# A change to a kernel

A Trainium2 kernel in raw Bass. Each change is traced through the code before it is run; then its result is given, and at the end why.

## The inputs

From the reference program:

~~~python
kernel_name = 'mk_gnn_resnorm_d2_gnn_r8_07e23e'
~~~

The reference program's inputs, by name, type and shape:

~~~text
x: float32 [6250, 128]
src: int32 [100000]
dst: int32 [100000]
edge_attr_16: float32 [100000, 16]
L0_gnn_Wl: float32 [3, 128, 128]
L0_gnn_bl: float32 [3, 128]
L0_gnn_Wr: float32 [3, 128, 128]
L1_gnn_Wf: float32 [128, 272]
L1_gnn_bf: float32 [128]
L1_gnn_Ws: float32 [128, 272]
L1_gnn_bs: float32 [128]
L1_gnn_bn_gamma: float32 [128]
L1_gnn_bn_beta: float32 [128]
L1_gnn_ln_gamma: float32 [128]
L1_gnn_ln_beta: float32 [128]
~~~

## The kernel

This version passes the check below. Parts that the changes do not touch are left out, as marked.

~~~python
import concourse.bass as bass
from concourse import mybir
from concourse.alu_op_type import AluOpType as ALU
from contextlib import ExitStack
P = 128
N = 6250
E = 100000
F = 128
ED = 16
NW = -(-N // P)
NP = NW * P
NT = -(-E // P)
EP = NT * P
G = 4
UB = 16
GB = UB // G
NS = -(-(NT + NW - 1) // UB) * UB
NG = NS // G
NC = -(-NS // P)
CW = 7
NCH = NW // CW
FA = F + 1
PAD = 1 << 20
EPS = 1e-5
assert NW == CW * NCH and EP == P * NT
def build_gnn(nc, x, xT, src, dst, ea, eaT, w0, bl, blT, w1, we, b1, bn, out):
    f32, i32, bf16 = mybir.dt.float32, mybir.dt.int32, mybir.dt.bfloat16
    ACT = mybir.ActivationFunctionType
    X = mybir.AxisListType.X
    ctx = ExitStack()
    with ctx:
        def sb(name, shape, dt=f32):
            return ctx.enter_context(nc.sbuf_tensor(name, shape, dt))
        def sem(name):
            return ctx.enter_context(nc.semaphore(name))
        def dram(name, shape, dt=f32):
            return nc.dram_tensor(name, shape, dt).ap()
        def every_partition(row, n):
            return bass.AP(row.tensor, row.offset, [[0, P], [1, n]])
        y_dram = dram("y_dram", (NP, F))
        q_dram = dram("q_dram", (NP, 2 * F))
        dst_sorted = dram("dst_sorted", (NT, P), i32)
        src_sorted = dram("src_sorted", (NT, P), i32)
        eaT_sorted = dram("eaT_sorted", (ED, EP))
        regs_dram = dram("regs_dram", (3, NC * P), i32)
        fb_dst = dram("fb_dst", (EP, 1), i32)
        fb_src = dram("fb_src", (EP, 1), i32)
        fb_ea = dram("fb_ea", (EP, ED))
        x_sb = sb("x_sb", [P, NW * F])
        acc = sb("acc", [P, NW * FA])
        pq = sb("pq", [P, NW * 2 * F])
        r_off = NW * F
        res = pq[:, r_off:2 * r_off]
        dlo = sb("dlo", [P, NC * P])
        srcs = sb("srcs", [P, NC * P], i32)
        regs = sb("regs", [1, 3 * NC * P], i32)
        xT_sb = acc[:, 0:NW * F]
        zero = sb("zero", [P, 1])
        iota = sb("iota", [P, P])
        ident = sb("ident", [P, P])
        ones = sb("ones", [P, P])
        mask = sb("mask", [P, P])
        w0_sb = sb("w0_sb", [P, 3, 2 * F])
        w1_sb = sb("w1_sb", [P, 4 * F])
        we_sb = sb("we_sb", [ED, 2 * F])
        blT_sb = sb("blT_sb", [P, 3])
        bl2 = sb("bl2", [P, F])
        b1_sb = sb("b1_sb", [P, 2 * F])
        bn_sb = sb("bn_sb", [P, 4, F])
        inv = sb("inv", [P, NW])
        cnt = sb("cnt", [P, NW])
        gath = sb("gath", [P, UB, 2 * F])
        msg = gath[:, :, 0:FA]
        qg = gath[:, :, :].rearrange("p (g t) f -> p g t f", t=G)
        idx = sb("idx", [P, UB], i32)
# ... lines 76 to 78 left out
        Y_STAGE, Q_STAGE = 1792, 1792
        oh4 = work[:, 3584:4096].rearrange("p (u f) -> p u f", f=P)
        tmp = work[:, 3584:4480].rearrange("p (u f) -> p u f", f=F)
        tmp2 = work[:, 4480:5376].rearrange("p (u f) -> p u f", f=F)
        x1c = work[:, 5376:6272].rearrange("p (u f) -> p u f", f=F)
        oh = work[:, 0:2048].rearrange("p (g t f) -> p g t f", g=GB, t=G)
        ohT = work[:, 2048:3072].rearrange("p (g t f) -> p g t f", g=2, t=G)
        pre = work[:, 3072:5120].rearrange("p (g t f) -> p g t f", g=2, t=G)
        lg = work[:, 5120:7168].rearrange("p (g t f) -> p g t f", g=2, t=G)
        sg = work[:, 7168:7680].rearrange("p (t f) -> p t f", t=G)
        sp_ = work[:, 7680:8192].rearrange("p (t f) -> p t f", t=G)
        mm = work[:, 8192:9216].rearrange("p (g t f) -> p g t f", g=2, t=G)
        ea_sb = sb("ea_sb", [ED, UB, P])
        mean = sb("mean", [P, F])
        bscale = sb("bscale", [P, F])
        small = sb("small", [P, 4, F])
        st6 = sb("st6", [P, CW, 6])
        mv = sb("mv", [P, CW, 2])
        ve = sb("ve", [P, CW])
        rs = sb("rs", [P, CW])
        rt = sb("rt", [P, CW])
        nm = sb("nm", [P, CW])
# ... lines 101 to 107 left out
        def part(n, dt=f32):
            v = pq[:, at[0]:at[0] + n]
            at[0] += n
            return v if dt == f32 else v.bitcast(dt)
        d_nat = part(NT + 1, i32)
        d_f = part(NT + 1)
        junk = part(NT)
        d_win = work[:, 5376:5376 + NT // 2].bitcast(bf16)
        d_rows = part(NC * P, i32)
        s_rows = part(NC * P, i32)
        d_rowsf = part(NC * P)
        s_rowsf = part(NC * P)
        assert at[0] <= r_off
        NB = NW + 1
        sch = sb("sch", [P, 20, 52])
        schi = sb("schi", [P, 4, 52], i32)
        kcol = sb("kcol", [P, NC])
        tki = sb("tki", [P, NC], i32)
        tabf = sb("tabf", [P, 3, NC])
        tabi = sb("tabi", [P, 3, NC], i32)
        flag = sb("flag", [P, 1], i32)
        tri = sb("tri", [P, P])
        fd = sb("fd", [P, 1], i32)
# ... lines 131 to 138 left out
        ps = ctx.enter_context(nc.psum_tensor("ps", [P, 8, 512], f32))
        ps_prod = ps[:, 0:4, :].rearrange("p b (h f) -> p (b h) f", h=2)
        ps_tr = ps[:, 4:8, :].rearrange("p b (h f) -> p (b h) f", h=4)
        ps_pre = ps[:, 0:4, :].rearrange("p (g b) (h f) -> p g (b h) f", g=2, h=2)
        ps_ohT = ps[:, 4:6, :].rearrange("p g (t f) -> p g t f", t=G)
        ps_agg = ps[:, 6:8, :].rearrange("p g (t f) -> p g t f", t=G)
        names = """const loads dnat w0_in xT_first xT_rest y_written products dve cnt S
            tki tab tab_back idx_given idx_sorted ea_sorted rows rowsf rows_tr dlo_ready srcs_ready
            fl f_onehot f_rank f_pos f_scattered f_done
            idx_ready onehots tiles_added tiles_summed h_ready h_transposed h_copied
            prod_act prod_dve var_z rs_z coef_z x1_ready x1_tr x1_copied x1_prod p_done q_staged q_written x_kept acc_clear
            qi oh1 oh_tr oh_copied pre_ready added absd expd logd diffd sigd spd msgd agg
            agg_added bn_sum bn_sq sq_ready sq_used cen_ready bv_var bv_rs
            passed y_free q_free o_free f_free h_scaled var_a rs_a coef_a normed_a a_used var_b rs_b coef_b o_ready o_written ones_col"""
        s = {n: sem("s_" + n) for n in names.split()}
        s_msg = [sem(f"s_msg{u}") for u in range(UB)]
        s_qg = [sem(f"s_qg{g}") for g in range(GB)]
        s_ea = [sem(f"s_ea{g}") for g in range(GB)]
        LOADS = 8
        FROM_ONE = ("products", "prod_act", "prod_dve", "h_copied", "x1_copied", "x1_prod", "h_transposed", "x1_tr", "x_kept", "o_ready", "spd", "msgd", "diffd", "y_free", "o_free", "f_free")
        block = ctx.enter_context(nc.Block())
        def alone(engine):
            engine.sem_inc(s["passed"], 1)
        PAIRS = [(0, 1), (2, 3), (4, 5), (6,)]
        QUADS = [(0, 1, 2, 3), (4, 5, 6)]
        XT_PARTS = [(0, 2), (2, NCH)]
        P_BANKS = (0, 1, 6, 7)
        def y_staged(slot, w=0, n=CW):
            return work[:, bass.ds(slot * (CW * F) + (Y_STAGE + w * F), n * F)].rearrange("p (u f) -> p u f", f=F)
        def q_staged(slot, w=0, n=CW):
            return work[:, bass.ds(slot * (CW * 2 * F) + (Q_STAGE + w * 2 * F), n * 2 * F)]\
                .rearrange("p (u f) -> p u f", f=2 * F)
        def chunk(t, it, n):
            return t[:, bass.ds(it * (CW * n), CW * n)].rearrange("p (u f) -> p u f", f=n)
        @block.sync
        def _(sp):
# ... lines 175 to 182 left out
            for part_, (c0, c1) in zip(("xT_first", "xT_rest"), XT_PARTS):
                sp.dma_start(xT_sb[:, c0 * CW * P:c1 * CW * P], xT[:, c0 * CW * P:c1 * CW * P]).then_inc(s[part_], 16)
            d2 = dst[0:EP].rearrange("(t e) -> t e", e=P)
            s2 = src[0:EP].rearrange("(t e) -> t e", e=P)
            sp.dma_start(dst_sorted, d2).then_inc(s["idx_given"], 16)
            sp.dma_start(src_sorted, s2).then_inc(s["idx_given"], 16)
            with sp.Fori(0, NCH) as it:
                sp.wait_ge(s["prod_act"], (it + 1) * 2 + 1)
                sp.dma_start(y_dram[bass.ds(it * (CW * P), CW * P), :].rearrange("(u p) f -> p u f", p=P),
                             y_staged(it % 2)).then_inc(s["y_written"], 16)
                sp.wait_ge(s["y_written"], (it + 1) * 16)
                sp.sem_inc(s["y_free"], 1)
            sp.wait_ge(s["tki"], 1)
            unsorted = sp.value_load(flag[0:1, 0:1], min_val=0, max_val=P)
            with sp.If(unsorted > 0):
                with sp.Fori(0, NT) as t:
                    sp.wait_ge(s["f_free"], t + 1)
                    with nc.allow_non_contiguous_dma(reason="a column of indices"):
                        sp.dma_start(fd[:, :], dst[bass.ds(t * P, P)].rearrange("(e o) -> e o", o=1)).then_inc(s["fl"], 16)
# ... lines 202 to 207 left out
                with nc.allow_non_contiguous_dma(reason="edge attributes transposed"):
                    for h in range(2):
                        sp.dma_start(eaT_sorted[:, h * EP // 2:(h + 1) * EP // 2],
                                     fb_ea[h * EP // 2:(h + 1) * EP // 2, :].rearrange("e k -> k e"))\
                            .then_inc(s["ea_sorted"], 16)
            sp.wait_ge(s["tab"], 1)
            with nc.allow_non_contiguous_dma(reason="the schedule, transposed"):
# ... lines 215 to 218 left out
            with sp.If(unsorted < 1):
                sp.wait_ge(s["rows"], 2 * NC * 16)
                for h in range(2):
                    sp.dma_start(eaT_sorted[:, h * EP // 2:(h + 1) * EP // 2],
                                 eaT[:, h * EP // 2:(h + 1) * EP // 2]).then_inc(s["ea_sorted"], 16)
            with sp.Fori(0, 2) as layer:
                with sp.Fori(0, NCH) as it:
                    sp.wait_ge(s["prod_act"], ((layer + 1) * NCH + it + 1) * 2 + 1)
                    sp.wait_ge(s["prod_dve"], ((layer + 1) * NCH + it + 1) * 2 + 1)
                    sp.dma_start(y_dram[bass.ds(it * (CW * P), CW * P), :].rearrange("(u p) f -> p u f", p=P),
                                 y_staged(it % 2)).then_inc(s["y_written"], 16)
                    sp.wait_ge(s["y_written"], ((layer + 1) * NCH + it + 1) * 16)
                    sp.sem_inc(s["y_free"], 1)
            with sp.Fori(0, NCH) as it:
                sp.wait_ge(s["q_staged"], (it + 1) * 4 + 2)
                sp.dma_start(q_dram[bass.ds(it * (CW * P), CW * P), :].rearrange("(u p) f -> p u f", p=P),
                             q_staged(it % 2)).then_inc(s["q_written"], 16)
                sp.wait_ge(s["q_written"], (it + 1) * 16)
                sp.sem_inc(s["q_free"], 1)
            sp.wait_ge(s["ea_sorted"], 32)
            tile_regs = [sp.alloc_register(f"sp_tile{u}") for u in range(UB)]
            with sp.Fori(0, NG // GB) as m:
                sp.reg_load(tile_regs, regs[0:1, bass.ds(m * UB + 2 * NC * P, UB)])
                cols = [sp.snap(r, min_val=0, max_val=EP - P) for r in tile_regs]
                for g in range(GB):
                    sp.wait_ge(s["pre_ready"], m * GB + g + 1)
                    alone(sp)
                    for t in range(G):
                        sp.dma_start(ea_sb[:, g * G + t, :], eaT_sorted[:, bass.ds(cols[g * G + t], P)])\
                            .then_inc(s_ea[g], 16)
            full = N // P // CW * CW
            with sp.Fori(0, NCH - 1) as it:
                sp.wait_ge(s["o_ready"], it + 1 + 1)
                sp.dma_start(out[bass.ds(it * (CW * P), CW * P), :].rearrange("(u p) f -> p u f", p=P), hr)\
                    .then_inc(s["o_written"], 16)
                sp.wait_ge(s["o_written"], (it + 1) * 16)
                sp.sem_inc(s["o_free"], 1)
            sp.wait_ge(s["o_ready"], NCH + 1)
            last = (NCH - 1) * CW * P
            nfull = (N - last) // P
# ... lines 259 to 264 left out
        def _(pool):
# ... lines 266 to 271 left out
            gp.iota(iota[:, :], pattern=[[1, P]], base=0, channel_multiplier=0,
                    allow_small_or_imprecise_dtypes=True).then_inc(s["const"], 1)
            gp.iota(kcol[:, :], pattern=[[P, NC]], base=0, channel_multiplier=1,
                    allow_small_or_imprecise_dtypes=True).then_inc(s["const"], 1)
            pool.wait_ge(s["const"], 6)
            gp.affine_select(out=ident[:, :], in_=ident[:, :], compare_op=ALU.not_equal, fill=1.0, base=0,
# ... lines 278 to 293 left out
                    pool.sem_inc(s["f_free"], 1)
# ... lines 295 to 300 left out
            def sage_gathers(layer):
                pool.wait_ge(s["y_written"], (layer + 1) * (NCH * 16))
                alone(pool)
                with pool.Fori(0, NS // UB) as it:
                    for half in range(2):
                        pool.wait_ge(s["idx_ready"], layer * (2 * NS // UB) + it * 2 + half + 1)
                        alone(pool)
                        for u in range(half * UB // 2, (half + 1) * UB // 2):
                            pool.indirect_dma_start(
                                msg[:, u, 0:F], None, y_dram,
                                bass.IndirectOffsetOnAxis(ap=idx[:, u:u + 1], axis=0)).then_inc(s_msg[u], 16)
# ... lines 312 to 316 left out
                gp.tensor_copy(chunk(x_sb, it, F), x1c).then_inc(s["x_kept"], 1)
# ... lines 318 to 344 left out
        def _(pe):
# ... lines 346 to 377 left out
            def sage_sums(layer):
                with pe.Fori(0, NS // UB) as it:
                    for u in range(UB):
                        step = layer * NS + it * UB + u
                        pe.wait_ge(s_msg[u], layer * (NS // UB * 16) + (it + 1) * 16)
                        pe.wait_ge(s["onehots"], step + 1)
                        pe.wait_ge(s["tiles_added"], step + 1)
                        te.matmul(ps[:, u % 4, 0:FA], lhsT=oh4[:, u % 4, :], rhs=msg[:, u, :],
                                  start=True, stop=True).then_inc(s["tiles_summed"], 1)
            def sage_layer(layer):
                sage_sums(layer)
                pe.wait_ge(s["tiles_added"], (layer + 1) * NS + 4)
                alone(pe)
                with pe.Fori(0, NCH) as it:
                    c = layer * NCH + it
                    for k, wins in enumerate(QUADS):
                        pe.wait_ge(s["h_ready"], c * CW + wins[-1] + 1)
                        pe.wait_ge(s["h_copied"], c * 2 + 1)
                        for u in wins:
                            last = te.transpose(ps_tr[:, u, :], hr[:, u, :], ident[:, :])
                        last.then_inc(s["h_transposed"], 1)
                    for b, wins in enumerate(PAIRS):
                        pe.wait_ge(s["h_copied"], c * 2 + b // 2 + 1 + 1)
                        pe.wait_ge(s["prod_dve"] if b % 2 else s["prod_act"], (c + NCH) * 2 + 1)
                        for u in wins:
                            last = te.matmul(ps_prod[:, u, :], lhsT=hT[:, u, :],
                                             rhs=w0_sb[:, bass.ds(layer + 1, 1), :].rearrange("p a n -> p (a n)"),
                                             start=True, stop=True)
                        last.then_inc(s["products"], 1)
            with pe.Fori(0, 2) as layer:
                sage_layer(layer)
            sage_sums(2)
            pe.wait_ge(s["tiles_added"], 3 * NS + 4)
            with pe.Fori(0, NCH) as it:
                pe.wait_ge(s["x1_ready"], it + 1)
                pe.wait_ge(s["x1_copied"], it * 2 + 1)
                for wins in QUADS:
                    for u in wins:
                        last = te.transpose(ps_tr[:, u, :], x1c[:, u, :], ident[:, :])
                    last.then_inc(s["x1_tr"], 1)
                for b, wins in enumerate(PAIRS):
                    pe.wait_ge(s["x1_copied"], it * 2 + b // 2 + 1 + 1)
                    pe.wait_ge(s["p_done"], it * 4 + b + 1)
                    pe.wait_ge(s["q_staged"], it * 4 + b + 1)
                    for h in range(2):
                        for u in wins:
                            last = te.matmul(ps[:, 2 + b % 2 if h else P_BANKS[b], u % 2 * 2 * F:(u % 2 + 1) * 2 * F],
                                             lhsT=hT[:, u, :],
                                             rhs=w1_sb[:, h * 2 * F:(h + 1) * 2 * F], start=True, stop=True)
                    last.then_inc(s["x1_prod"], 1)
            pe.wait_ge(s["p_done"], NCH * 4 + 4)
            pe.wait_ge(s["q_staged"], NCH * 4 + 2)
            w_regs = [pe.alloc_register(f"pe_w{u}") for u in range(UB)]
            def load_windows(first):
                pe.reg_load(w_regs, regs[0:1, bass.ds(first + NC * P, UB)])
                return [pe.snap(r, min_val=0, max_val=(NW - 1) * 2 * F) for r in w_regs]
            def ok(g):
                return not isinstance(g, int) or 0 <= g < NG
            def conv_step(j, slot, m, wins, shift):
                g = j - 1
                if ok(g):
                    pe.wait_ge(s["oh_copied"], g + 3)
                    pe.wait_ge(s_ea[(slot - 1) % GB], ((g // GB if isinstance(g, int) else m - (1 if slot == 0 else 0)) + 1) * 64)
                    pe.wait_ge(s["added"], g + 3)
                    for t in range(G):
                        o = ps_pre[:, (slot - 1) % 2, t, :]
                        te.matmul(o, lhsT=ohT[:, (slot - 1) % 2, t, :],
                                  rhs=pq[:, bass.ds(wins[(slot - shift) * G + t], 2 * F)],
                                  start=True, stop=False)
                        last = te.matmul(o, lhsT=ea_sb[:, (slot - 1) % GB * G + t, :], rhs=we_sb[:, :],
                                         start=False, stop=True)
                    last.then_inc(s["pre_ready"], 1)
                if ok(j):
                    pe.wait_ge(s["oh1"], j + 1)
                    pe.wait_ge(s["oh_copied"], j + 1)
                    for t in range(G):
                        last = te.transpose(ps_ohT[:, slot % 2, t, :], oh[:, slot, t, :], ident[:, :])
                    last.then_inc(s["oh_tr"], 1)
                g = j - 3
                if ok(g):
                    pe.wait_ge(s["msgd"], g + 1 + 1)
                    pe.wait_ge(s["agg_added"], g * G + G)
                    for t in range(G):
# ... lines 461 to 471 left out
            for j in range(NG, NG + GB):
                conv_step(j, j % GB, NG // GB, wins, 0)
            pe.wait_ge(s["agg_added"], NS + 8)
            a3 = acc[:, :].rearrange("p (w f) -> p w f", f=FA)
            for w in range(0, NW, 4):
# ... lines 477 to 487 left out
        def _(act):
# ... lines 489 to 493 left out
            act.dma_start(w1_sb[:, :], w1).then_inc(s["loads"], 16)
            act.dma_start(we_sb[:, :], we).then_inc(s["loads"], 16)
            half = NW // 2 * P
            xv = x.rearrange("(w p) f -> p w f", p=P)
# ... lines 498 to 500 left out
            def first_products(it):
                act.wait_ge(s["products"], (it + 1) * 4 + 1)
                sc.copy(y_staged(it % 2), ps_prod[:, 0:CW, 0:F]).then_inc(s["prod_act"], 2)
                sc.copy(chunk(res, it, F), ps_prod[:, 0:CW, F:2 * F]).then_inc(s["prod_dve"], 2)
            first_products(0)
            with act.Fori(1, NCH) as it:
                act.wait_ge(s["y_free"], it)
                first_products(it)
            act.wait_ge(s["rows_tr"], 1)
            act.wait_ge(s["loads"], LOADS * 16)
            sc.copy(dlo[:, :], ps_tr[:, 0:NC, :].rearrange("p c e -> p (c e)")).then_inc(s["dlo_ready"], 1)
            act.wait_ge(s["srcs_ready"], 1)
            def sage_indices(layer):
                with act.Fori(0, NS // UB) as it:
                    for half in range(2):
                        at_ = it * UB + half * (UB // 2)
                        act.wait_ge(s["tiles_summed"], layer * NS + at_ + UB // 2)
                        sc.copy(idx[:, half * UB // 2:(half + 1) * UB // 2], srcs[:, bass.ds(at_, UB // 2)])\
                            .then_inc(s["idx_ready"], 1)
            with act.Fori(0, 2) as layer:
                sage_indices(layer)
                with act.Fori(0, NCH) as it:
                    c = layer * NCH + it
                    act.wait_ge(s["products"], (c + NCH) * 4 + 1)
                    for k, wins in enumerate(QUADS):
                        act.wait_ge(s["h_transposed"], c * 2 + k + 1 + 1)
                        alone(act)
                        sc.activation(hT[:, wins[0]:wins[-1] + 1, :], ps_tr[:, wins[0]:wins[-1] + 1, :], ACT.Relu,
                                      bias=blT_sb[:, bass.ds(layer, 1)]).then_inc(s["h_copied"], 1)
                    act.wait_ge(s["y_free"], c + NCH)
                    for b in (0, 2):
                        act.wait_ge(s["products"], (c + NCH) * 4 + b + 1 + 1)
                        w, n = PAIRS[b][0], len(PAIRS[b])
                        sc.copy(y_staged(it % 2, w, n), ps_prod[:, w:w + n, 0:F])
                        sc.copy(res[:, bass.ds(it * (CW * F) + w * F, n * F)].rearrange("p (u f) -> p u f", f=F),
                                ps_prod[:, w:w + n, F:2 * F]).then_inc(s["prod_act"], 1)
            sage_indices(2)
            act.preload_act_table_set("natural_log_exp_and_others")
            def inverse_deviation(k, n, ve_, rs_, used):
                act.wait_ge(s["var_" + k], n + 1)
                if not isinstance(n, int) or n > 0:
                    act.wait_ge(s[used[0]], n + used[1])
                sc.activation(rs_[:, :], ve_[:, :], ACT.Ln).then_inc(s["rs_" + k], 1)
                act.wait_ge(s["rs_" + k], n * 2 + 1)
                sc.activation(rs_[:, :], rs_[:, :], ACT.Exp, scale=-0.5).then_inc(s["rs_" + k], 1)
            def apply_norm(out_, in_, rs_, nm_):
                for u in range(CW):
                    last = sc.activation(out_[:, u, :], in_[:, u, :], ACT.Identity, bias=nm_[:, u:u + 1],
                                         scale=rs_[:, u:u + 1])
                return last
            def norm_x1(it):
                inverse_deviation("z", it, ve, rs, ("x1_ready", 0))
                act.wait_ge(s["coef_z"], it + 1)
                act.wait_ge(s["x_kept"], it + 1)
                act.wait_ge(s["x1_tr"], it * 2 + 1)
                apply_norm(x1c, hr, rs, nm).then_inc(s["x1_ready"], 1)
            def copy_q(it, last):
                act.wait_ge(s["x1_prod"], it * 4 + 1)
                for k, wins in enumerate(QUADS):
                    act.wait_ge(s["x1_tr"], it * 2 + k + 1 + 1)
                    sc.copy(hT[:, wins[0]:wins[-1] + 1, :], ps_tr[:, wins[0]:wins[-1] + 1, :]).then_inc(s["x1_copied"], 1)
                act.wait_ge(s["q_free"], it + 1)
                for b, wins in enumerate(PAIRS):
                    n = len(wins)
                    if b == 2 and not last:
                        norm_x1(it + 1)
                    act.wait_ge(s["x1_prod"], it * 4 + b + 1 + 1)
                    sc.copy(q_staged(it % 2, wins[0], n),
                            ps[:, 2 + b % 2, 0:n * 2 * F].rearrange("p (u f) -> p u f", f=2 * F)).then_inc(s["q_staged"], 1)
# ... lines 570 to 573 left out
            def ok(g):
                return not isinstance(g, int) or 0 <= g < NG
            def indices(g, slot):
                act.wait_ge(s["added"], g + 1)
                sc.copy(idx[:, slot * G:(slot + 1) * G], srcs[:, bass.ds(g * G, G)]).then_inc(s["qi"], 1)
            def conv_step(j, slot):
                g = j - 2
                if ok(g):
                    act.wait_ge(s["added"], g + 5)
                    if not isinstance(g, int) or g >= 1:
                        act.wait_ge(s["spd"], g)
                    log_ = lg[:, slot % 2, :, :]
                    sc.activation(log_, pre[:, slot % 2, :, :], ACT.Abs).then_inc(s["absd"], 1)
                if ok(j - 3):
                    act.wait_ge(s["diffd"], j - 3 + 2)
                    sc.activation(sg, sg, ACT.Exp).then_inc(s["sigd"], 1)
                if ok(g):
                    act.wait_ge(s["absd"], g + 1)
                    sc.activation(log_, log_, ACT.Exp, scale=-1.0).then_inc(s["expd"], 1)
                    act.wait_ge(s["expd"], g + 1)
                    sc.activation(log_, log_, ACT.Ln, bias=1.0).then_inc(s["logd"], 1)
                if ok(j + 2) and ok(j):
                    indices(j + 2, (slot + 2) % GB)
# ... lines 597 to 644 left out
        def _(dve):
# ... lines 646 to 648 left out
            def link(ins):
                chain[0] += 1
                ins.then_inc(s["dve"], 1)
                dve.wait_ge(s["dve"], base_chain[0] + chain[0])
            def in_loop(i, per_turn, before):
                base_chain[0] = before + i * per_turn
                chain[0] = 0
            S0, S_, AF, BF, NE, NN, ONE, C50, D50, DD, IND, KR, TK, WK, W128, JK = range(16)
            def row(r, a=0, b=NB):
                return sch[:, r, a:b]
# ... lines 659 to 707 left out
            with dve.If(unsorted > 0):
                with dve.Fori(0, NT) as t:
# ... lines 710 to 726 left out
                    v.tensor_copy(fpos[:, :], fcol[:, 2:3]).then_inc(s["f_pos"], 1)
            dve.wait_ge(s["products"], NCH * 4 + 1)
            v.memset(acc[:, :], 0.0).then_inc(s["acc_clear"], 1)
            dve.wait_ge(s["rows"], 2 * NC * 16)
# ... lines 731 to 736 left out
            dve.wait_ge(s["dlo_ready"], 1)
            dve.wait_ge(s["tab_back"], 64)
            dve.wait_ge(s["acc_clear"], 1)
            dve.wait_ge(s["loads"], LOADS * 16)
            w_regs = [dve.alloc_register(f"dve_w{u}") for u in range(UB)]
            a3 = acc[:, :].rearrange("p (w f) -> p w f", f=FA)
            def load_windows(first):
                dve.reg_load(w_regs, regs[0:1, bass.ds(first, UB)])
                return [dve.snap(r, min_val=0, max_val=(NW - 1) * FA) for r in w_regs]
            def sage_adds(layer):
                with dve.Fori(0, NS // UB) as it:
                    wins = load_windows(it * UB)
                    first = layer * NS + it * UB
                    def onehot(u):
                        dve.wait_ge(s["tiles_summed"], first + u + 13)
                        v.tensor_scalar(oh4[:, u % 4, :], iota[:, :], dlo[:, bass.ds(it * UB + u, 1)], None,
                                        ALU.is_equal).then_inc(s["onehots"], 1)
                    onehot(0)
                    onehot(1)
                    for u in range(UB):
                        if u + 2 < UB:
                            onehot(u + 2)
                        dve.wait_ge(s["tiles_summed"], first + u + 17)
                        dve.wait_ge(s["tiles_added"], first + u + 4)
                        a = acc[:, bass.ds(wins[u], FA)]
                        v.tensor_tensor(a, a, ps[:, u % 4, 0:FA], ALU.add).then_inc(s["tiles_added"], 1)
            def inverse_counts(layer):
                dve.wait_ge(s["tiles_added"], (layer + 1) * NS + 4)
                link(v.tensor_scalar(cnt[:, :], a3[:, :, F], 1.0, None, ALU.max))
                link(v.reciprocal(inv[:, :], cnt[:, :]))
                alone(dve)
            n_links = chain[0]
            with dve.Fori(0, 2) as layer:
                in_loop(layer, 2, n_links)
                sage_adds(layer)
                inverse_counts(layer)
                dve.wait_ge(s["prod_act"], (layer + 1) * (NCH * 2) + 1)
                dve.wait_ge(s["prod_dve"], (layer + 1) * (NCH * 2) + 1)
                alone(dve)
                def new_h(it):
                    c = layer * NCH + it
                    dve.wait_ge(s["h_transposed"], c * 2 + 1)
                    for u in range(CW):
                        w = it * CW + u
                        v.scalar_tensor_tensor(
                            out=hr[:, u, :], in0=acc[:, bass.ds(w * FA, F)], scalar=inv[:, bass.ds(w, 1)],
                            in1=res[:, bass.ds(w * F, F)], op0=ALU.mult, op1=ALU.add).then_inc(s["h_ready"], 1)
                    dve.wait_ge(s["h_ready"], (c + 1) * CW)
                    v.tensor_copy(acc[:, bass.ds(it * (CW * FA), CW * FA)], zero[:, :].to_broadcast([P, CW * FA]))\
                        .then_inc(s["acc_clear"], 1)
                def copy_products(it):
                    c = layer * NCH + it
                    dve.wait_ge(s["y_free"], c + NCH)
                    for b in (1, 3):
                        dve.wait_ge(s["products"], (c + NCH) * 4 + b + 1 + 1)
                        w, n = PAIRS[b][0], len(PAIRS[b])
                        v.tensor_copy(y_staged(it % 2, w, n), ps_prod[:, w:w + n, 0:F])
                        v.tensor_copy(res[:, bass.ds(it * (CW * F) + w * F, n * F)].rearrange("p (u f) -> p u f", f=F),
                                      ps_prod[:, w:w + n, F:2 * F]).then_inc(s["prod_dve"], 1)
                new_h(0)
                with dve.Fori(1, NCH) as it:
                    new_h(it)
                    copy_products(it - 1)
                copy_products(NCH - 1)
                dve.wait_ge(s["acc_clear"], (layer + 1) * NCH + 1)
            n_links += 4
            in_loop(0, 0, n_links)
            link(v.tensor_tensor(x_sb[:, :].rearrange("p (u f) -> p u f", f=F),
                                 x_sb[:, :].rearrange("p (u f) -> p u f", f=F),
                                 bl2[:, :].unsqueeze(1).to_broadcast([P, NW, F]), ALU.add))
            sage_adds(2)
            inverse_counts(2)
            dve.wait_ge(s["prod_act"], 3 * NCH * 2 + 1)
            dve.wait_ge(s["prod_dve"], 3 * NCH * 2 + 1)
            n_links += 3
            def statistics(k, src_, st, mv_, ve_):
                for u in range(CW):
                    last = v.bn_stats(st[:, u, :], src_[:, u, :])
                link(last)
                alone(dve)
                for u in range(CW):
                    last = v.bn_aggr(mv_[:, u, :], st[:, u, :])
                link(last)
                v.tensor_scalar(ve_[:, :], mv_[:, :, 1], EPS, None, ALU.add).then_inc(s["var_" + k], 1)
            def coefficients(k, n, mv_, ve_, rs_, nm_):
                dve.wait_ge(s["var_" + k], n + 1)
                dve.wait_ge(s["rs_" + k], (n + 1) * 2)
                newton(rs_[:, :], ve_[:, :], rt[:, :])
                v.scalar_tensor_tensor(out=nm_[:, :], in0=mv_[:, :, 0], scalar=-1.0, in1=rs_[:, :], op0=ALU.mult,
                                       op1=ALU.mult).then_inc(s["coef_" + k], 1)
            def newton(y, var_, t):
                link(v.tensor_tensor(t, y, y, ALU.mult))
                link(v.tensor_tensor(t, t, var_, ALU.mult))
                link(v.tensor_scalar(t, t, -0.5, 1.5, ALU.mult, ALU.add))
                link(v.tensor_tensor(y, y, t, ALU.mult))
            per = 8
            def new_x1(it):
                in_loop(it, per, n_links)
                if not isinstance(it, int) or it > 1:
                    add_b1(it - 2)
                if not isinstance(it, int) or it > 0:
                    dve.wait_ge(s["x1_ready"], it)
                for u in range(CW):
                    w = it * CW + u
                    last = v.scalar_tensor_tensor(
                        out=hr[:, u, :], in0=acc[:, bass.ds(w * FA, F)], scalar=inv[:, bass.ds(w, 1)],
                        in1=res[:, bass.ds(w * F, F)], op0=ALU.mult, op1=ALU.add)
                link(last)
                link(v.tensor_tensor(hr, hr, chunk(x_sb, it, F), ALU.add))
                statistics("z", hr, st6, mv, ve)
                coefficients("z", it, mv, ve, rs, nm)
                v.tensor_copy(acc[:, bass.ds(it * (CW * FA), CW * FA)], zero[:, :].to_broadcast([P, CW * FA]))\
                    .then_inc(s["acc_clear"], 1)
                assert chain[0] == per, chain[0]
            def add_b1(it):
                for b, wins in enumerate(PAIRS):
                    n = len(wins)
                    dve.wait_ge(s["x1_prod"], it * 4 + b + 1 + 1)
                    v.tensor_tensor(
                        pq[:, bass.ds(it * (CW * 2 * F) + wins[0] * 2 * F, n * 2 * F)].rearrange("p (u f) -> p u f", u=n),
                        ps[:, P_BANKS[b], 0:n * 2 * F].rearrange("p (u f) -> p u f", u=n),
                        b1_sb[:, :].unsqueeze(1).to_broadcast([P, n, 2 * F]), ALU.add).then_inc(s["p_done"], 1)
            new_x1(0)
            new_x1(1)
            with dve.Fori(2, NCH) as it:
                new_x1(it)
            add_b1(NCH - 2)
            add_b1(NCH - 1)
            n_links += per * NCH
            dve.wait_ge(s["acc_clear"], 3 * NCH + 1)
            dve.wait_ge(s["x_kept"], NCH + 1)
            dve.wait_ge(s["q_written"], NCH * 16)
            def ok(g):
                return not isinstance(g, int) or 0 <= g < NG
            def conv_step(j, slot, m, wins):
                def add_sum(t):
                    g = j - 4
                    if ok(g):
                        if t == 0:
                            dve.wait_ge(s["agg"], g + 5)
                        dve.wait_ge(s["agg_added"], g * G + t + 8)
                        a = acc[:, bass.ds(wins[slot * G + t], F)]
                        v.tensor_tensor(a, a, ps_agg[:, slot % 2, t, :], ALU.add).then_inc(s["agg_added"], 1)
                g = j - 2
                if ok(g):
# ... lines 882 to 884 left out
                    if not isinstance(g, int) or g >= 1:
                        dve.wait_ge(s["spd"], g)
                        dve.wait_ge(s["diffd"], g)
                    v.tensor_tensor(pre[:, slot % 2, :, :], ps_pre[:, slot % 2, :, :], qg[:, (slot - 2) % GB, :, :],
                                    ALU.add).then_inc(s["added"], 1)
# ... lines 890 to 892 left out
                if ok(g):
                    dve.wait_ge(s["logd"], g + 1)
                    dve.wait_ge(s["msgd"], g + 1)
                    v.scalar_tensor_tensor(out=sg, in0=pre_[:, :, 0:F], scalar=0.0, in1=log_[:, :, 0:F],
                                           op0=ALU.min, op1=ALU.subtract).then_inc(s["diffd"], 1)
                add_sum(1)
                if ok(g):
                    v.scalar_tensor_tensor(out=sp_, in0=pre_[:, :, F:2 * F], scalar=0.0, in1=log_[:, :, F:2 * F],
                                           op0=ALU.max, op1=ALU.add).then_inc(s["spd"], 1)
                add_sum(2)
                if ok(j):
# ... lines 904 to 908 left out
                if ok(g):
                    dve.wait_ge(s["sigd"], g + 1)
                    dve.wait_ge(s["spd"], g + 2)
                    dve.wait_ge(s["agg"], g + 3)
                    v.tensor_tensor(mm[:, (slot - 3) % 2, :, :], sg, sp_, ALU.mult).then_inc(s["msgd"], 1)
            for j in range(GB):
                conv_step(j, j, 0, None)
# ... lines 916 to 930 left out
            NQ = -(-NW // 4)
# ... lines 932 to 968 left out
_INS = ["x", "xT", "src", "dst", "ea", "eaT", "w0", "bl", "blT", "w1", "we", "b1", "bn"]
def kernel(**inputs):
# ... lines 971 to 975 left out
    def padded(v, n, fill=0):
        return np.concatenate([v, np.full((n - v.shape[0],) + v.shape[1:], fill, v.dtype)])
# ... lines 978 to 993 left out
    for name in _INS:
        v = np.ascontiguousarray(arrays[name])
        ins[f"in_{name}"] = v
        args.append(nc.dram_tensor(f"in_{name}", v.shape, mybir.dt.from_np(v.dtype), kind="ExternalInput").ap())
    out = nc.dram_tensor("out", (N, F), mybir.dt.from_np(np.dtype(f)), kind="ExternalOutput").ap()
# ... lines 999 to 1002 left out
~~~

## The check

Each version is built for the chip and then run in the instruction-level simulator with its race detector on. The run must end, and the outputs must be finite and agree with the reference within bounds. A version can fail by a data race, a semaphore race, a deadlock, NaN or inf, wrong values, a read of memory that it has not written, or a refusal by the build. The simulator fills memory that was never written with NaN and refuses most reads of bytes that still belong to an earlier tile.

## Change 1, to the kernel above

~~~diff
--- before.py
+++ after.py
@@ -20,8 +20,12 @@
 CW = 7
 NCH = NW // CW
 FA = F + 1
+EA_TURNS = 46
+EA_C = EP * ED // P // EA_TURNS
+EA_GROUPS = [(0, 0), (0, 1), (0, 2), (1, 0), (1, 1), (1, 2), (2, 0), (2, 1)]
 PAD = 1 << 20
 EPS = 1e-5
+assert EP * ED == P * EA_TURNS * EA_C and EA_TURNS < NS // UB
 assert NW == CW * NCH and EP == P * NT
 def build_gnn(nc, x, xT, src, dst, ea, eaT, w0, bl, blT, w1, we, b1, bn, out):
     f32, i32, bf16 = mybir.dt.float32, mybir.dt.int32, mybir.dt.bfloat16
@@ -42,6 +46,7 @@
         dst_sorted = dram("dst_sorted", (NT, P), i32)
         src_sorted = dram("src_sorted", (NT, P), i32)
         eaT_sorted = dram("eaT_sorted", (ED, EP))
+        ea_parts = dram("ea_parts", (len(EA_GROUPS) * ED, EP), bf16)
         regs_dram = dram("regs_dram", (3, NC * P), i32)
         fb_dst = dram("fb_dst", (EP, 1), i32)
         fb_src = dram("fb_src", (EP, 1), i32)
@@ -63,6 +68,8 @@
         w0_sb = sb("w0_sb", [P, 3, 2 * F])
         w1_sb = sb("w1_sb", [P, 4 * F])
         we_sb = sb("we_sb", [ED, 2 * F])
+        we_part = sb("we_part", [ED, 3, 2 * F], bf16)
+        we_rows = sb("we_rows", [P, 2 * F], bf16)
         blT_sb = sb("blT_sb", [P, 3])
         bl2 = sb("bl2", [P, F])
         b1_sb = sb("b1_sb", [P, 2 * F])
@@ -88,7 +95,7 @@
         sg = work[:, 7168:7680].rearrange("p (t f) -> p t f", t=G)
         sp_ = work[:, 7680:8192].rearrange("p (t f) -> p t f", t=G)
         mm = work[:, 8192:9216].rearrange("p (g t f) -> p g t f", g=2, t=G)
-        ea_sb = sb("ea_sb", [ED, UB, P])
+        ea_sb = sb("ea_sb", [P, UB, P], bf16)
         mean = sb("mean", [P, F])
         bscale = sb("bscale", [P, F])
         small = sb("small", [P, 4, F])
@@ -118,6 +125,9 @@
         d_rowsf = part(NC * P)
         s_rowsf = part(NC * P)
         assert at[0] <= r_off
+        ea_part = [pq[:, 1024 + k * EA_C // 2:1024 + (k + 1) * EA_C // 2].bitcast(bf16) for k in range(3)]
+        def ea_chunk(n):
+            return pq[:, bass.ds(n % 2 * EA_C, EA_C)]
         NB = NW + 1
         sch = sb("sch", [P, 20, 52])
         schi = sb("schi", [P, 4, 52], i32)
@@ -147,6 +157,7 @@
             fl f_onehot f_rank f_pos f_scattered f_done
             idx_ready onehots tiles_added tiles_summed h_ready h_transposed h_copied
             prod_act prod_dve var_z rs_z coef_z x1_ready x1_tr x1_copied x1_prod p_done q_staged q_written x_kept acc_clear
+            ea_in ea_1 ea_r1 ea_2 ea_r2 ea_3 ea_written ea_free we_split we_in
             qi oh1 oh_tr oh_copied pre_ready added absd expd logd diffd sigd spd msgd agg
             agg_added bn_sum bn_sq sq_ready sq_used cen_ready bv_var bv_rs
             passed y_free q_free o_free f_free h_scaled var_a rs_a coef_a normed_a a_used var_b rs_b coef_b o_ready o_written ones_col"""
@@ -155,7 +166,7 @@
         s_qg = [sem(f"s_qg{g}") for g in range(GB)]
         s_ea = [sem(f"s_ea{g}") for g in range(GB)]
         LOADS = 8
-        FROM_ONE = ("products", "prod_act", "prod_dve", "h_copied", "x1_copied", "x1_prod", "h_transposed", "x1_tr", "x_kept", "o_ready", "spd", "msgd", "diffd", "y_free", "o_free", "f_free")
+        FROM_ONE = ("products", "prod_act", "prod_dve", "h_copied", "x1_copied", "x1_prod", "h_transposed", "x1_tr", "x_kept", "o_ready", "ea_free", "spd", "msgd", "diffd", "y_free", "o_free", "f_free")
         block = ctx.enter_context(nc.Block())
         def alone(engine):
             engine.sem_inc(s["passed"], 1)
@@ -229,13 +240,37 @@
                                  y_staged(it % 2)).then_inc(s["y_written"], 16)
                     sp.wait_ge(s["y_written"], ((layer + 1) * NCH + it + 1) * 16)
                     sp.sem_inc(s["y_free"], 1)
+            sp.wait_ge(s["we_split"], 1)
+            for k, (_, part_) in enumerate(EA_GROUPS):
+                sp.dma_start(we_rows[k * ED:(k + 1) * ED, :], we_part[:, part_, :]).then_inc(s["we_in"], 16)
+            sp.wait_ge(s["ea_sorted"], 32)
+            ea_flat = eaT_sorted.rearrange("k e -> (k e)").rearrange("(p c) -> p c", p=P)
+            parts_flat = ea_parts.rearrange("(g k) e -> g (k e)", k=ED).rearrange("g (p c) -> g p c", p=P)
+            for n in range(2):
+                sp.dma_start(ea_chunk(n), ea_flat[:, n * EA_C:(n + 1) * EA_C]).then_inc(s["ea_in"], 16)
+                sp.wait_ge(s["ea_in"], (n + 1) * 16)
+            def store_parts(n):
+                for part_, ready in enumerate(("ea_1", "ea_2", "ea_3")):
+                    sp.wait_ge(s[ready], n + 1)
+                    for k, (mine, _) in enumerate(EA_GROUPS):
+                        if mine == part_:
+                            sp.dma_start(parts_flat[k, :, bass.ds(n * EA_C, EA_C)], ea_part[part_])\
+                                .then_inc(s["ea_written"], 16)
+                sp.wait_ge(s["ea_written"], (n + 1) * (16 * len(EA_GROUPS)))
+                sp.sem_inc(s["ea_free"], 1)
+            with sp.Fori(0, EA_TURNS - 2) as n:
+                store_parts(n)
+                sp.dma_start(ea_chunk(n), ea_flat[:, bass.ds((n + 2) * EA_C, EA_C)]).then_inc(s["ea_in"], 16)
+                sp.wait_ge(s["ea_in"], (n + 3) * 16)
+                alone(sp)
+            store_parts(EA_TURNS - 2)
+            store_parts(EA_TURNS - 1)
             with sp.Fori(0, NCH) as it:
                 sp.wait_ge(s["q_staged"], (it + 1) * 4 + 2)
                 sp.dma_start(q_dram[bass.ds(it * (CW * P), CW * P), :].rearrange("(u p) f -> p u f", p=P),
                              q_staged(it % 2)).then_inc(s["q_written"], 16)
                 sp.wait_ge(s["q_written"], (it + 1) * 16)
                 sp.sem_inc(s["q_free"], 1)
-            sp.wait_ge(s["ea_sorted"], 32)
             tile_regs = [sp.alloc_register(f"sp_tile{u}") for u in range(UB)]
             with sp.Fori(0, NG // GB) as m:
                 sp.reg_load(tile_regs, regs[0:1, bass.ds(m * UB + 2 * NC * P, UB)])
@@ -244,7 +279,7 @@
                     sp.wait_ge(s["pre_ready"], m * GB + g + 1)
                     alone(sp)
                     for t in range(G):
-                        sp.dma_start(ea_sb[:, g * G + t, :], eaT_sorted[:, bass.ds(cols[g * G + t], P)])\
+                        sp.dma_start(ea_sb[:, g * G + t, :], ea_parts[:, bass.ds(cols[g * G + t], P)])\
                             .then_inc(s_ea[g], 16)
             full = N // P // CW * CW
             with sp.Fori(0, NCH - 1) as it:
@@ -425,6 +460,7 @@
                                              lhsT=hT[:, u, :],
                                              rhs=w1_sb[:, h * 2 * F:(h + 1) * 2 * F], start=True, stop=True)
                     last.then_inc(s["x1_prod"], 1)
+            pe.wait_ge(s["we_in"], 16 * len(EA_GROUPS))
             pe.wait_ge(s["p_done"], NCH * 4 + 4)
             pe.wait_ge(s["q_staged"], NCH * 4 + 2)
             w_regs = [pe.alloc_register(f"pe_w{u}") for u in range(UB)]
@@ -444,7 +480,7 @@
                         te.matmul(o, lhsT=ohT[:, (slot - 1) % 2, t, :],
                                   rhs=pq[:, bass.ds(wins[(slot - shift) * G + t], 2 * F)],
                                   start=True, stop=False)
-                        last = te.matmul(o, lhsT=ea_sb[:, (slot - 1) % GB * G + t, :], rhs=we_sb[:, :],
+                        last = te.matmul(o, lhsT=ea_sb[:, (slot - 1) % GB * G + t, :], rhs=we_rows[:, :],
                                          start=False, stop=True)
                     last.then_inc(s["pre_ready"], 1)
                 if ok(j):
@@ -510,13 +546,26 @@
             act.wait_ge(s["loads"], LOADS * 16)
             sc.copy(dlo[:, :], ps_tr[:, 0:NC, :].rearrange("p c e -> p (c e)")).then_inc(s["dlo_ready"], 1)
             act.wait_ge(s["srcs_ready"], 1)
-            def sage_indices(layer):
-                with act.Fori(0, NS // UB) as it:
+            def ea_first_part(n):
+                act.wait_ge(s["ea_in"], (n + 1) * 16)
+                act.wait_ge(s["ea_free"], n + 1)
+                alone(act)
+                sc.copy(ea_part[0], ea_chunk(n)).then_inc(s["ea_1"], 1)
+            def ea_next_part(n, k):
+                act.wait_ge(s[f"ea_r{k}"], n + 1)
+                alone(act)
+                sc.copy(ea_part[k], ea_chunk(n)).then_inc(s[f"ea_{k + 1}"], 1)
+            def sage_indices(layer, a=0, b=NS // UB, first_part=False, other_parts=False):
+                with act.Fori(a, b) as it:
                     for half in range(2):
                         at_ = it * UB + half * (UB // 2)
                         act.wait_ge(s["tiles_summed"], layer * NS + at_ + UB // 2)
                         sc.copy(idx[:, half * UB // 2:(half + 1) * UB // 2], srcs[:, bass.ds(at_, UB // 2)])\
                             .then_inc(s["idx_ready"], 1)
+                        if other_parts:
+                            ea_next_part(it - 1, half + 1)
+                    if first_part:
+                        ea_first_part(it)
             with act.Fori(0, 2) as layer:
                 sage_indices(layer)
                 with act.Fori(0, NCH) as it:
@@ -534,7 +583,10 @@
                         sc.copy(y_staged(it % 2, w, n), ps_prod[:, w:w + n, 0:F])
                         sc.copy(res[:, bass.ds(it * (CW * F) + w * F, n * F)].rearrange("p (u f) -> p u f", f=F),
                                 ps_prod[:, w:w + n, F:2 * F]).then_inc(s["prod_act"], 1)
-            sage_indices(2)
+            sage_indices(2, 0, 1, first_part=True)
+            sage_indices(2, 1, EA_TURNS, first_part=True, other_parts=True)
+            sage_indices(2, EA_TURNS, EA_TURNS + 1, other_parts=True)
+            sage_indices(2, EA_TURNS + 1)
             act.preload_act_table_set("natural_log_exp_and_others")
             def inverse_deviation(k, n, ve_, rs_, used):
                 act.wait_ge(s["var_" + k], n + 1)
@@ -743,8 +795,12 @@
             def load_windows(first):
                 dve.reg_load(w_regs, regs[0:1, bass.ds(first, UB)])
                 return [dve.snap(r, min_val=0, max_val=(NW - 1) * FA) for r in w_regs]
-            def sage_adds(layer):
-                with dve.Fori(0, NS // UB) as it:
+            def ea_rest(n, k):
+                dve.wait_ge(s[f"ea_{k}"], n + 1)
+                alone(dve)
+                v.tensor_tensor(ea_chunk(n), ea_chunk(n), ea_part[k - 1], ALU.subtract).then_inc(s[f"ea_r{k}"], 1)
+            def sage_adds(layer, a=0, b=NS // UB, split=False):
+                with dve.Fori(a, b) as it:
                     wins = load_windows(it * UB)
                     first = layer * NS + it * UB
                     def onehot(u):
@@ -760,6 +816,8 @@
                         dve.wait_ge(s["tiles_added"], first + u + 4)
                         a = acc[:, bass.ds(wins[u], FA)]
                         v.tensor_tensor(a, a, ps[:, u % 4, 0:FA], ALU.add).then_inc(s["tiles_added"], 1)
+                        if split and u % (UB // 2) == UB // 2 - 1:
+                            ea_rest(it, u // (UB // 2) + 1)
             def inverse_counts(layer):
                 dve.wait_ge(s["tiles_added"], (layer + 1) * NS + 4)
                 link(v.tensor_scalar(cnt[:, :], a3[:, :, F], 1.0, None, ALU.max))
@@ -804,11 +862,18 @@
             link(v.tensor_tensor(x_sb[:, :].rearrange("p (u f) -> p u f", f=F),
                                  x_sb[:, :].rearrange("p (u f) -> p u f", f=F),
                                  bl2[:, :].unsqueeze(1).to_broadcast([P, NW, F]), ALU.add))
-            sage_adds(2)
+            for k in range(3):
+                last = v.tensor_copy(we_part[:, k, :], we_sb[:, :])
+                if k < 2:
+                    link(last)
+                    link(v.tensor_tensor(we_sb[:, :], we_sb[:, :], we_part[:, k, :], ALU.subtract))
+            last.then_inc(s["we_split"], 1)
+            sage_adds(2, 0, EA_TURNS, split=True)
+            sage_adds(2, EA_TURNS)
             inverse_counts(2)
             dve.wait_ge(s["prod_act"], 3 * NCH * 2 + 1)
             dve.wait_ge(s["prod_dve"], 3 * NCH * 2 + 1)
-            n_links += 3
+            n_links += 7
             def statistics(k, src_, st, mv_, ve_):
                 for u in range(CW):
                     last = v.bn_stats(st[:, u, :], src_[:, u, :])
~~~

### Trace

1. The hunks, in order.
 - Constants EA_TURNS, EA_C, EA_GROUPS and an assert.
 - DRAM `ea_parts`, bf16, 8*16 = 128 rows by EP.
 - SBUF `we_part` and `we_rows`; `ea_sb` becomes [128, 16, 128] bf16.
 - Views `ea_part` and `ea_chunk` over `pq`.
 - Ten semaphores; `ea_free` joins FROM_ONE.
 - SP: loads `we_rows`, loads chunks, stores the parts, moves the `ea_sorted` wait up; edge loads now read `ea_parts`.
 - PE: a wait on `we_in`; the second matmul takes `we_rows`.
 - ACT: `ea_first_part` and `ea_next_part` inside `sage_indices(2, ...)`, split in four ranges.
 - DVE: `ea_rest` in `sage_adds`, the split of `we_sb`, and `n_links += 7`.

2. Sizes. NW = 49, NCH = 7, NT = 782, EP = 100096. EP*ED/128 = 12512, and 12512/46 = 272 exactly, so EA_C = 272. NS = ceil(830/16)*16 = 832, so NS/UB = 52 > 46. The assert holds. `ea_sb` falls from 8192 to 4096 bytes per partition, while `we_part` adds 1536 and `we_rows` 512, so SBUF use shrinks. Names plus the three lists, with ten more, stay below the 256 semaphores on the core, of which some are reserved.

3. Views. `ea_chunk` covers `pq` columns 0..543. `ea_part[k]` covers 1024+136k, 136 fp32 columns seen as 272 bf16; all three cover 1024..1431. `res` starts at 6272, so the living half is not touched. The setup views (`d_nat` and others) share the low half. SP first loads a chunk after `sp.wait_ge(s["we_split"], 1)`, which DVE posts after both layers, long after the index setup. That closes the earlier side.

4. Weight split. For k = 0 and 1 the copy is linked, the subtraction is linked, and k = 2 copies the rest. Links: 1 for the bias add, 4 here, 2 in `inverse_counts(2)`, in all 7. The old 3 plus 4 matches `n_links += 7`. The last copy posts `we_split`; SP then fills `we_rows` at partitions 16k..16k+15 by eight DMAs. PE waits for 128, the full count. Each group's row pair (i, j) puts ea part i against we part j; eight products of nine are kept, missing only (2,2), which is tiny.

5. Does the layout of `ea_parts` agree with its reader? `parts_flat[k]` is row block k seen as (p c), and `ea_flat` is the same view of `eaT_sorted`. Each flat position maps to itself, so row 16k+r holds part of attribute r. The reader takes 128 rows by 128 columns, which fits `ea_sb[:, slot, :]`. K = 128 with both operands bf16 and an fp32 PSUM output is legal; the group keeps start on its first matmul.

6. Turn 0. ACT waits `ea_in` >= 16 and `ea_free` >= 1 (starts at 1), copies chunk 0 to part 0, `ea_1` = 1. DVE after u = 7 waits `ea_1` >= 1, subtracts, `ea_r1` = 1. ACT in turn 1, half 0, waits `ea_r1` >= 1 and posts `ea_2` = 1. DVE after u = 15 of turn 0 waits `ea_2` >= 1. Can this lock? ACT's half 0 of turn 1 needs `tiles_summed` >= 2*832+24; DVE waits with offset 17 for its own sum, so the start value is 16 and this means 8 sums of turn 0. Those need nothing behind DVE's wait at u = 15. Half 1 needs 16 sums, and DVE has added u = 15 before it waits. No cycle.

7. A middle trip, n = 20. ACT turn 20 copies part 1 of turn 19 after `ea_r1` >= 20, part 2 after `ea_r2` >= 20, then part 0 of turn 20 after `ea_free` >= 21, that is 20 stores complete. The store of 19 needs `ea_3` >= 20, posted just before. SP reloads chunk n%2 only after `store_parts(n)`, whose `ea_3` wait follows the last reader of the chunk. One DMA is in flight on `ea_in` at a time, and `ea_written` is awaited at 128 per turn in full. The Trainium skill (DMA: Bandwidth & Descriptors) says only the full increment means the data has landed; these waits take the full total.

8. The last trip. ACT turn 45 waits `ea_free` >= 46: 45 stores, turns 0..44. ACT turn 46 makes parts 1 and 2 of turn 45. SP runs `store_parts(45)`: eight DMAs that read `pq` 1024..1431, and then `ea_free` rises to 47. Who waits for 47, or for `ea_written` >= 46*128? Only SP waits for `ea_written`; ACT's last `ea_free` wait is 46. The diff adds no waits elsewhere.

9. Who next writes those columns? DVE's `add_b1(0)`, b = 2: n = 2, wins[0] = 4, so `pq` 1024..1535. This covers all three parts. Its wait is `x1_prod` >= 4. PE's product for b = 2 waits `x1_copied` >= 3, `p_done` >= 3 and `q_staged` >= 3. PE's last wait, NCH*4+2, shows `q_staged` starts at 2, so 3 is ACT's first q copy of it = 0.

10. Does SP stand in that path? ACT's copy waits `q_free` >= it+1 = 1. SP's first `q_free` increment follows `q_written` of it = 0, which itself needs that staging (`q_staged` >= 6). So the 1 must come from the initial value, whose lines are left out, and not from SP's loop. The path before is `x1_ready` from ACT and DVE, and `x_kept`, whose start value 1 meets ACT's first wait. None is reached from `store_parts(45)`. Lines 570-573 of ACT are left out, but no new semaphore can be waited on there, for the diff would show it.

11. Do the chunk columns suffer likewise? `add_b1(0)` b = 0 and 1 write 0..1023. The last chunk reader is ACT's turn 46 copy, earlier on ACT's FIFO than the `x1_ready` work that DVE's path waits for, and SP's last load was awaited through `ea_in`. Those close. Only the DMA source reads of turn 45 stay open. A DMA does not follow any engine's queue; the skill states that the ordering an author has is the completion semaphore.

12. Later reads of `ea_parts` are issued by SP after its own full `ea_written` wait, so DRAM is ordered. PE's `we_rows` read is closed by `we_in`.

13. Weighing. The arithmetic, counts and layout hold, and no deadlock was found. One pair is unordered: SP's stores of the last turn reading `pq` 1024..1431, against DVE's write of `pq` 1024..1535 in `add_b1(0)`. In time five sage turns separate them, so values would likely be right, but no semaphore orders them, and a detector working by order should report it. The forecast is a data race; the leftover chance is that hidden lines or the detector's method cover it.

Verdict before the run: it fails with a data race (chance of passing: 23 in 100).

### Result

The version failed with a data race.

~~~text
RaceCondition: Single-core race (core 0)
WRITE(pq) without proper synchronization with prior op READ(pq) that updates s_ea_written to 5808, but this WRITE only waited on s_ea_written >= 5760. The prior op is SDMA packets on HWDGE queue of SP (qSPDynamicHW) engines 0,1,2,3,4,5,6,7,8,9,10,11,12,13,14,15 (#449 on engine 0).
Prior Instruction I-330 :  SP DMACopy out=[dt.bfloat16@ea_parts_set+3215312:[[12512, 128], [1, 272]]] in=[dt.bfloat16@pq_set+2048:[[25088, 128], [1, 272]]] queue=qSPDynamicHW mode=Copy oob_is_err=True cce_op=AluOpType.bypass single_packet=False ant_dge_precooked=True  update:S[s_ea_written]+=16
Current Instruction I-4383 : DVE TensorTensor out=[dt.float32@pq_set:R[DVE_tmp_4388][[12544, 128], [1, 512]]] in=[dt.float32@ps_set+3072:[[4096, 128], [1, 512]], dt.float32@b1_sb_set:[[256, 128], [0, 2], [1, 256]]] op=AluOpType.add  update:S[s_p_done]++1
~~~

## Trying a fix

Steps 8, 9 and 13 found it: 5760 is 45*128, and 5808 counts the third store of turn 45, reading part 0. I-4383 is `add_b1`, b = 2, from bank 6. DVE must wait for the last turn's whole total, 46*128 = 5888.

~~~diff
--- before.py
+++ after.py
@@ -874,4 +874,5 @@
             dve.wait_ge(s["prod_act"], 3 * NCH * 2 + 1)
             dve.wait_ge(s["prod_dve"], 3 * NCH * 2 + 1)
+            dve.wait_ge(s["ea_written"], EA_TURNS * (16 * len(EA_GROUPS)))
             n_links += 7
             def statistics(k, src_, st, mv_, ve_):
~~~

DVE now passes 5888 before any `add_b1`, so all eight stores of turn 45 have read their source. SP's stores need `ea_3` at 46, which rests on sums and subtractions that DVE has issued before the new wait, so no cycle shows. No increment follows 5888. `n_links` is unchanged, as the wait is not a link. The risk left is a second fault hidden by the first, in left-out lines or in the values. Chance of passing: 88 in 100.

The patched version passed the check.

The pass bears out that every store of the last turn is now complete before `add_b1`, and that the wait locks nothing in the simulator; the patched version was not run on a chip. The patch cures the fault and keeps the whole change. It also orders `new_x1(0)` and `new_x1(1)` after the last stores, although the printed lines show neither of them writing `pq` (`hr`, which they write, is defined in left-out lines); by those lines the wait could stand after `new_x1(1)`, which was not run.

## Why change 1 failed

The rule comes from the Trainium skill's page DMA: Bandwidth & Descriptors: the ordering a kernel author has is the completion semaphore, and only its full count means that the data has landed; in this kernel nothing that DVE had awaited, directly or through a chain of waits, covered the last turn's stores. Before the change no DMA in the printed lines used these columns between the index setup and `add_b1`, so DVE needed no such wait. A chip could be harmed too: a late store would put P-product bytes into `ea_parts`. With several sage turns between, it would probably come out right (not run).

The trace in hindsight. The trace's forecast was right. Step 8 decided it, by finding no consumer for `ea_free` = 47; step 9 then found the overwriting columns. Step 10 rested on left-out start values when it said the 1 "must come from the initial value"; the message settles that SP's loop did not order the first write. Step 11's chunk columns are borne out by the failing run: `add_b1(0)` writes them at b = 0 and 1, before b = 2, and the detector stopped only at b = 2. The patched version's pass could not show this alone, because its added wait also orders ACT's last chunk copy through `ea_3`; it does bear out the absence of deadlock in step 6. The trace named no second fault, and the pass shows none behind the first.

To carry over. When a change lends a buffer to a DMA pipeline that frees slots by a semaphore, check that the buffer's next owner is ordered after the final count, by its own wait or through a chain of waits, since the pipeline's own waits for a free slot do not cover its last turns (here the last one).
